# A change to a kernel

A Trainium2 kernel in raw Bass. Each change is traced through the code before it is run; then its result is given, and at the end why.

## The inputs

The reference program's inputs, by name, type and shape:

~~~text
x: float32 [64, 64, 1024]
itok_B_4_50: int32 [64]
itok_B_0_15: int32 [64]
L0_cond_A: float32 [64, 1024, 16]
L0_cond_B: float32 [64, 16, 1024]
L0_cond2_weights: float32 [16, 64, 64]
L0_ffn_W_base: float32 [1024, 1024]
L0_ffn_b_base: float32 [1024]
L0_ffn_W_router: float32 [8, 1024]
L0_ffn_A_stack: float32 [8, 16, 1024]
L0_ffn_B_stack: float32 [8, 1024, 16]
~~~

## The kernel

This version passes the check below. Parts that the changes do not touch are left out, as marked.

~~~python
from contextlib import ExitStack
import concourse.bass as bass
import numpy as np
from concourse import mybir
F32 = mybir.dt.float32
F32R = mybir.dt.float32r
I32 = mybir.dt.int32
U32 = mybir.dt.uint32
ALU = mybir.AluOpType
ACT = mybir.ActivationFunctionType
P = 128
NS, C, L = 64, 64, 1024
R = 16
E = 8
NT = NS * C // P
SPT = P // C
GS = P // R
NG = NS // GS
TPG = NT // NG
KC = L // P
Q = L // 4
# ... lines 22 to 32 stand in the diff
TALL = P + 1 + E
SMALL = TALL + P + STK
DCOLS = 2 * NCE + 6 * Q + NCE
KCOLS = 5 * Q
def constants():
    def cos(n):
        return np.cos(2 * np.pi * (n % L) / L)
    def sin(n):
        s = np.sin(2 * np.pi * (n % L) / L)
        return np.where(n % H == 0, 0.0, s)
    i = np.arange(P)
    even = np.concatenate([2 * i, H - 2 * i])
    odd = np.concatenate([2 * i + 1, H - 1 - 2 * i])
    l = np.arange(Q)[:, None]
    ce = np.zeros((Q, NCE))
# ... lines 48 to 55 left out
    mid = np.zeros((P, NCE))
    mid[0, :Q] = np.rint(cos(Q * even))
# ... lines 58 to 60 left out
    dft = np.concatenate([*chunks(ce), *chunks(se), *chunks(co), *chunks(so), mid], axis=1)
    c = np.arange(Q)
    wt = np.full((P, 1), 2.0 / L)
# ... lines 64 to 67 left out
    q = np.zeros((P, Q))
    q[0] = 2.0 / L * np.rint(cos(Q * d_even))
    back = np.concatenate([w0 * cos(fe * d_even), wt * cos(fo * d_even),
                           w0 * cos(fe * d_odd), wt * cos(fo * d_odd), q], axis=1)
    small = np.zeros((P, SMALL))
# ... lines 73 to 80 stand in the diff
          dft, back, small, out):
    with ExitStack() as ctx:
        def sb(name, shape, dt=F32):
            return ctx.enter_context(nc.sbuf_tensor(name, shape, dt))
        y2_d = [nc.dram_tensor(f"y2_d{u}", (P * 2 * L, 1), F32, kind="Internal").ap() for u in range(U)]
        const = sb("const", [P, SMALL])
# ... lines 87 to 95 stand in the diff
        bs_hi = sb("bs_hi", [P, L], F32R)
        bs_lo = sb("bs_lo", [P, L], F32R)
        back_hi = sb("back_hi", [P, 5, Q], F32R)
# ... lines 99 to 104 stand in the diff
    ident, mask, repeat, rowbase, iota8 = v["ident"], v["mask"], v["repeat"], v["rowbase"], v["iota8"]
    ids, bias, dft_m = v["ids"], v["bias"], v["dft_m"]
    wt_hi, wt_lo, aw = v["wt_hi"], v["wt_lo"], v["aw"]
    bs_hi, bs_lo, back_hi, back_lo = v["bs_hi"], v["bs_lo"], v["back_hi"], v["back_lo"]
    with ExitStack() as ctx:
        def sb(name, shape, dt=F32):
            return ctx.enter_context(nc.sbuf_tensor(name, shape, dt))
        def ps(name, cols):
            return ctx.enter_context(nc.psum_tensor(name, [P, cols], F32))
        def sem(name):
# ... lines 115 to 121 stand in the diff
        sq = turn[:, :].rearrange("p (a b h r) -> p a b h r", a=2, b=2, h=2)
# ... lines 123 to 130 stand in the diff
        corr0 = [sb(f"corr0_{k}", [P, 1]) for k in range(2)]
        rolled = [sb(f"rolled{n}", [P, L]) for n in range(RB)]
        val = sb("val", [P, 8])
        idx = sb("idx", [P, 8], U32)
        is_mid = sb("is_mid", [P, 2])
        not_mid = sb("not_mid", [P, 2])
        part = sb("part", [P, 2])
# ... lines 138 to 144 stand in the diff
        ex_inv = sb("ex_inv", [P, 1])
        weight = sb("weight", [P, NSEL + 1])
        rval = sb("rval", [P, 8])
        ridx = sb("ridx", [P, 8], U32)
        ridx_f = sb("ridx_f", [P, 2])
        rneg = sb("rneg", [P, 1])
# ... lines 151 to 156 left out
        ht_hi = sb("ht_hi", [P, P], F32R)
        ht_lo = sb("ht_lo", [P, P], F32R)
        x2_hi = sb("x2_hi", [P, KC, P], F32R)
        x2_lo = sb("x2_lo", [P, KC, P], F32R)
        r1 = sb("r1", [P, L])
        a_raw = r1[:, :].rearrange("p (s j r) -> p s j r", s=GS, j=KC)
        at = r1
        r2 = sb("r2", [P, 2 * (H + 1)])
        a_perm = r2[:, 0:L].rearrange("p (j c) -> p j c", j=KC)
        ft = r2[:, 0:L].rearrange("p (k c) -> p k c", k=KC)
# ... lines 167 to 170 left out
        bt = sb("bt", [P, KC, P])
        g_hi = sb("g_hi", [P, 2, L], F32R)
        g_lo = sb("g_lo", [P, 2, L], F32R)
# ... lines 174 to 181 stand in the diff
        back_in = sem("back_in")
        st_in = sem("st_in")
        bias_in = sem("bias_in")
        w_in = [sem(f"w_in{n}") for n in range(RB)]
# ... lines 186 to 192 stand in the diff
        out_saved = [sem(f"out_saved{n}") for n in range(NROW)]
        bst_side = sem("bst_side")
        st_ps = sem("st_ps")
# ... lines 196 to 221 left out
        x2_mm = sem("x2_mm")
        h_mm = sem("h_mm")
        ht_mm = sem("ht_mm")
        out_mm = sem("out_mm")
        xt_out = sem("xt_out")
# ... lines 227 to 229 left out
        y_free = sem("y_free")
# ... lines 231 to 233 left out
        ht_h = sem("ht_h")
# ... lines 235 to 239 left out
        top_step = sem("top_step")
        w_step = sem("w_step")
        sum_step = sem("sum_step")
        r_step = sem("r_step")
        hc_out = sem("hc_out")
        ht_l = sem("ht_l")
# ... lines 246 to 251 left out
        TOPS, RS, FS = 15, 9, 6
        SUMS = NSEL + 1
# ... lines 254 to 258 left out
        def has_attn(s):
            return s < NT
        def has(t):
            return 0 <= t < NT
        def has_group(g):
            return g < NG
        def adapter_loads(u, i):
            return (i * (U // 2) + u // 2 + 1) * 48
        def load_w(eng, m):
            if m >= RB:
                eng.wait_ge(w_ps, m - RB + 1)
            eng.dma_start(rolled[m % RB][:, :], v["w_base"].rearrange("(m p) i -> m p i", p=P)[m]
                          ).then_inc(w_in[m % RB], 16)
        def w_at(m):
            return t_ps if m in (0, 2, 3) else o_ps
        @blk.sync
        def _(sp):
# ... lines 276 to 279 left out
            def sample_id(n, most):
                return sp.value_load(ids[0:1, bass.ds(n, 1)], min_val=0, max_val=most)
            def load_a(g):
                for s in range(GS):
                    n = sample_id(g * GS + s, NS - 1)
                    if s == 0 and g > 0:
                        sp.wait_ge(g_h, 2 * g)
                        sp.wait_ge(g_lo_at, g)
                        sp.wait_ge(f1, 3 * g)
                    sp.dma_start(a_dst[:, s, :], a_src[bass.ds(n, 1)].rearrange("o p f -> (o p) f")
                                 ).then_inc(a_in, 16)
            def load_b(g, dst=b_raw):
                for s in range(GS):
                    n = sample_id(g * GS + s, NS - 1)
                    if s == 0 and g > 0:
                        sp.wait_ge(ft_ps, g + 1)
                    sp.dma_start(dst[s * R:(s + 1) * R, :],
                                 v["ad_b"][bass.ds(n, 1)].rearrange("o r l -> (o r) l")).then_inc(b_in, 16)
            def load_row(t):
                n = t % NROW
                if t >= NROW:
                    sp.wait_ge(out_saved[n], t // NROW * 16)
                elif t == 1:
                    sp.wait_ge(st_ps, 2)
                elif t == 2:
                    sp.wait_ge(bt_ps, 1)
                sp.dma_start(row[n][:, :], x_t[t]).then_inc(row_in[n], 16)
            def load_adapter(t, u, i):
                if u == 0:
                    sp.wait_ge(g_h, 2 * i + 2)
                    sp.wait_ge(g_lo_at, i + 1)
                    sp.wait_ge(g_lo_sp, i + 1)
                if t >= 2:
                    sp.wait_ge(y_mm, t - 1)
                k = u % 2
                for n, src in enumerate((g_hi, g_lo, g_hi)):
# ... lines 316 to 335 stand in the diff
                    load_b(i + 1)
                t = s - LAG
# ... lines 338 to 343 stand in the diff
            load_a(0)
            load_row(0)
            sp.wait_ge(bst_side, 1)
            load_b(0, row[2])
# ... lines 348 to 354 stand in the diff
            load_a(1)
            slots(slot)
            for n in range(NROW):
                sp.wait_ge(out_saved[n], 16 * len(range(n, NT, NROW)))
        @blk.tensor
        def _(pe):
            def three(dst, pairs, start, stop):
                n, last = 0, None
                todo = [(a, b) for (ah, al), (bh, bl) in pairs for a, b in ((ah, bh), (ah, bl), (al, bh))]
                for a, b in todo:
                    last = pe.matmul(dst, a, b, start=start and n == 0, stop=stop and n == len(todo) - 1)
                    n += 1
                return last
            def transposed(dst, chunks):
                for n, src in enumerate(chunks):
                    last = pe.transpose(dst[:, n * P:(n + 1) * P], src, ident)
                return last
            def a_transposed(g):
                pe.wait_ge(a_side, g + 1)
                transposed(x_ps, [a_perm[:, j, :] for j in range(KC)]).then_inc(at_ps, 1)
            def fold_transposed(g):
                pe.wait_ge(f2, 5 * g + 5)
                transposed(x_ps, [fold2[:, j // 2, (j % 2) * P:(j % 2 + 1) * P] for j in range(KC)]
                           ).then_inc(ft_ps, 1)
# ... lines 379 to 393 stand in the diff
                mm(od[:, 0:Q], 2, sines + 2 * Q, Q, start=True)
                mm(od[:, 0:Q], 3, sines + 3 * Q, Q)
                mm(od[:, Q:2 * Q], 6, sines + 4 * Q, Q)
                mm(od[:, Q:2 * Q], 7, sines + 5 * Q, Q, stop=True).then_inc(sp_ps, 1)
            def b_transposed(g, src=b_raw, dst=x_ps):
                pe.wait_ge(b_in, (g + 1) * 16 * GS)
                transposed(dst, [src[:, j * P:(j + 1) * P] for j in range(KC)]).then_inc(bt_ps, 1)
            def x_transposed(s, half):
                rows = row[s % NROW]
                if half == 0:
                    pe.wait_ge(row_in[s % NROW], (s // NROW + 1) * 16)
                    if s > 0:
                        pe.wait_ge(y_free, s)
                for c in range(4 * half, 4 * half + 4):
                    last = pe.transpose(t_ps[:, c * P:(c + 1) * P], rows[:, c * P:(c + 1) * P], ident)
                last.then_inc(xt_ps, 1)
# ... lines 410 to 422 stand in the diff
                pe.matmul(s_ps, repeat, bx, start=True, stop=True).then_inc(s_mm, 1)
            def spectrum(s, u, i):
                pe.wait_ge(adapter_in[u % 2], adapter_loads(u, i))
                pe.wait_ge(s_lo, s + 1)
                pe.wait_ge(xt_out, 2 * s + 2)
                for c in range(KC):
                    last = pe.matmul(t_ps[:, c * P:(c + 1) * P], adapter[u % 2][:, L + c * P:L + (c + 1) * P],
                                     s_t[:, :], start=True, stop=True)
                last.then_inc(spec_mm, 1)
            def adapter_out(s, u):
                pe.wait_ge(sq_out, s + 1)
                for h in range(2):
                    last = pe.matmul(t_ps[:, h * 512:(h + 1) * 512], s_t[:, :],
# ... lines 436 to 441 stand in the diff
                    return (eo_hi[:, n, :], eo_lo[:, n, :]), (back_hi[:, n, :], back_lo[:, n, :])
                three(c_ps[:, 0:Q], [pair(2), pair(3)], True, True)
                three(c_ps[:, Q:2 * Q], [pair(0), pair(1)], True, False)
                pe.matmul(c_ps[:, Q:2 * Q], eo_hi[:, 4, :], back_hi[:, 4, :], start=False, stop=False)
# ... lines 446 to 456 stand in the diff
            def project(t):
                if t > 0:
                    pe.wait_ge(ht_l, t)
                for c in range(KC):
                    if c % 4 == 0:
                        pe.wait_ge(x2_f, 2 * t + 1 + c // 4)
                    last = pe.matmul(h_ps[:, 0:HW], x2[:, c, :], aw[:, c, :], start=c == 0, stop=c == KC - 1)
                last.then_inc(h_mm, 1)
            def h_transposed(t):
                pe.wait_ge(hc_out, t + 1)
                pe.transpose(ht_ps, hc, ident).then_inc(ht_mm, 1)
# ... lines 468 to 476 left out
            def experts(t):
                pe.wait_ge(ht_l, t + 1)
                for h in range(2):
                    cols = slice(h * 512, (h + 1) * 512)
                    last = three(o_ps[:, cols], [((ht_hi[:, :], ht_lo[:, :]), (bs_hi[:, cols], bs_lo[:, cols]))],
                                 False, True)
                last.then_inc(out_mm, 1)
            def w_transposed(m):
                pe.wait_ge(w_in[m % RB], 16 * (m // RB + 1))
                pe.wait_ge(*((st_out, 1), (bs_l, 1), (w_l, 1), (w_l, 3), (bt_out, 1), (w_l, 5), (w_l, 6),
                             (w_l, 7))[m])
                transposed(w_at(m), [rolled[m % RB][:, j * P:(j + 1) * P] for j in range(KC)]).then_inc(w_ps, 1)
            def slot(s, u, i):
                t, m, g = s - LAG, s - LAG + 1, i + 1
                attn, ffn, prep = has_attn(s), has(t), has_group(g)
                if ffn:
                    project(t)
# ... lines 494 to 509 stand in the diff
                        a_spectrum(g, False)
                    if c == 4 and attn:
# ... lines 512 to 515 left out
                        b_transposed(g)
                    if c == 6 and u == 1 and prep:
# ... lines 518 to 523 stand in the diff
                    experts(t)
                if has(m):
# ... lines 526 to 535 left out
                if attn:
                    correlation(s)
            pe.wait_ge(small_in, 32)
            pe.wait_ge(st_in, 48)
            for k in range(KC):
                at0 = (k // 3) * 512 + (k % 3) * HW
                dst = t_ps[:, at0:at0 + HW] if k < 6 else c_ps[:, (k - 6) * HW:(k - 5) * HW]
                pe.transpose(dst[:, 0:P], a_st[:, k * P:(k + 1) * P], ident)
                last = pe.transpose(dst[:, P:HW], r_st[0:E, k * P:(k + 1) * P], ident[0:E, 0:E])
            last.then_inc(st_ps, 1)
            pe.wait_ge(bst_side, 1)
            transposed(o_ps, [a_perm[:, j, :] for j in range(KC)]).then_inc(st_ps, 1)
# ... lines 548 to 550 left out
            w_transposed(2)
            fold_transposed(0)
# ... lines 553 to 559 stand in the diff
            x_transposed(0, 0)
            x_transposed(0, 1)
# ... lines 562 to 569 left out
        def _(act):
            def copy(dst, src):
                return act.activation(dst, src, ACT.Copy)
# ... lines 573 to 583 left out
            def a_out(g):
                act.wait_ge(at_ps, g + 1)
                act.wait_ge(a_side, g + 1)
                for b in range(2):
                    copy(at[:, :].rearrange("q (p j) -> q j p", j=KC)[:, 4 * b:4 * b + 4, :],
                         x_ps[:, b * 512:(b + 1) * 512].rearrange("q (j p) -> q j p", j=4)).then_inc(at_out, 1)
            def fold_out(g):
                act.wait_ge(ft_ps, g + 1)
                copy(r2[:, 0:L], x_ps[:, :]).then_inc(ft_out, 1)
            def a_high(g, u, i):
# ... lines 594 to 596 left out
                copy(g_hi[:, 0, :], at[:, :]).then_inc(g_h, 1)
            def spectrum_high(g):
                act.wait_ge(sp_ps, g + 1)
                copy(g_hi[:, 1, :], x_ps[:, :]).then_inc(g_h, 1)
            def b_out(g, src=x_ps):
                act.wait_ge(bt_ps, g + 1)
                copy(bt[:, :, :].rearrange("p k c -> p (k c)"), src[:, :]).then_inc(bt_out, 1)
            def w_high(m):
                act.wait_ge(w_ps, m + 1)
                copy(wt_hi[:, :, m * P:(m + 1) * P],
                     w_at(m)[:, :].rearrange("p (k o) -> p k o", k=KC)).then_inc(w_h, 1)
            def x_out(s, t):
                for h in range(2):
                    act.wait_ge(xt_ps, 2 * s + 1 + h)
                    if h == 0 and has(t):
                        act.wait_ge(h_mm, t + 1)
                    elif h == 0 and s > 0:
                        act.wait_ge(fold_step, FS * s)
                    act.activation(xt[:, 4 * h:4 * h + 4, :].rearrange("p k c -> p (k c)"),
                                   t_ps[:, h * 512:(h + 1) * 512], ACT.Copy).then_inc(xt_out, 1)
            def stack_high(s):
                act.wait_ge(s_mm, s + 1)
                if s > 0:
                    act.wait_ge(y_mm, s)
                act.activation(s_t[:, :], s_ps, ACT.Copy).then_inc(s_hi, 1)
# ... lines 622 to 627 stand in the diff
                        act.wait_ge(w_step, 2 * last)
                    act.activation(ex[:, :], val[:, 0:NSEL + 1], ACT.Exp, bias=neg_max[:, :],
                                   accum_out=ex_sum[:, :]).then_inc(exp_out, 1)
                if has(t):
# ... lines 632 to 646 stand in the diff
                    a_high(g, u, i)
                if attn:
                    act.wait_ge(spec_mm, s + 1)
                    act.activation(turn[:, :], t_ps[:, :], ACT.Square).then_inc(sq_out, 1)
                if s == 0:
                    w_high(KC - 2)
# ... lines 653 to 656 left out
                if attn:
                    act.wait_ge(y_mm, s + 1)
                    if s > 0:
# ... lines 660 to 670 stand in the diff
                        act.wait_ge(eo_l, s)
                    act.activation(eo_hi[:, :, :].rearrange("p a r -> p (a r)"),
                                   eo[:, :, :].rearrange("p a r -> p (a r)"), ACT.Copy).then_inc(eo_h, 1)
                if s == 0:
                    w_high(KC - 1)
# ... lines 676 to 679 left out
                if has(m):
                    for h in range(2):
                        act.wait_ge(x2_mm, 2 * m + 1 + h)
                        act.activation(x2[:, 4 * h:4 * h + 4, :].rearrange("p k r -> p (k r)"),
                                       x_ps[:, h * 512:(h + 1) * 512], ACT.Copy).then_inc(x2_f, 1)
                        act.activation(x2_hi[:, 4 * h:4 * h + 4, :].rearrange("p k r -> p (k r)"),
                                       x_ps[:, h * 512:(h + 1) * 512], ACT.Copy).then_inc(x2_h, 1)
                if u == 3 and has_group(g + 1):
                    a_beside(g + 1)
            act.dma_start(v["const"][:, 0:TALL], v["small"][:, 0:TALL]).then_inc(small_in, 16)
            act.dma_start(row[2][:, :].rearrange("p (e f) -> p e f", e=E),
# ... lines 691 to 697 stand in the diff
            for m in range(1, RB):
                load_w(act, m)
            act.wait_ge(st_ps, 1)
            copy(aw[:, 0:3, :], t_ps[:, 0:3 * HW].rearrange("p (k c) -> p k c", k=3))
            copy(aw[:, 3:6, :], t_ps[:, 512:512 + 3 * HW].rearrange("p (k c) -> p k c", k=3)).then_inc(st_out, 1)
            copy(aw[:, 6:8, :], c_ps[:, 0:2 * HW].rearrange("p (k c) -> p k c", k=2)).then_inc(st_out, 1)
            act.wait_ge(st_ps, 2)
# ... lines 705 to 711 stand in the diff
                          ).then_inc(bias_in, 16)
            w_high(0)
# ... lines 714 to 724 left out
            x_out(0, -LAG)
# ... lines 726 to 731 left out
        def _(dve):
            def low(dst, src, hi):
                return dve.tensor_tensor(dst, src, hi.bitcast(F32), ALU.subtract)
            def top_delays(s, k):
                n = [TOPS * s]
                def step(ins, wait=True):
                    ins.then_inc(top_step, 1)
                    n[0] = n[0] + 1
                    if wait:
                        dve.wait_ge(top_step, n[0])
                corr = c_ps[:, :]
# ... lines 743 to 745 left out
                step(dve.max(val[:, :], corr), False)
                dve.wait_ge(top_step, n[0])
# ... lines 748 to 761 stand in the diff
                step(dve.scalar_tensor_tensor(val[:, 3:5], is_mid[:, :], val[:, 2:3], part[:, :],
                                              ALU.mult, ALU.add), False)
                step(dve.tensor_copy(val[:, 5:6], corr0[k][:, :]), False)
            def weights(s):
# ... lines 766 to 768 left out
                if s > 0:
                    dve.wait_ge(sum_step, SUMS * s)
                dve.tensor_scalar(weight[:, :], ex[:, :], ex_inv[:, :], None, ALU.mult).then_inc(w_step, 1)
                dve.wait_ge(w_step, 2 * s + 2)
            def add_y(s):
                rows = row[s % NROW]
# ... lines 775 to 801 stand in the diff
                step(dve.tensor_scalar(comb[:, 0, :], iota8, ridx_f[:, 0:1], rp[:, 0:1], ALU.is_equal, ALU.mult),
                     False)
                step(dve.tensor_scalar(comb[:, 1, :], iota8, ridx_f[:, 1:2], rp[:, 1:2], ALU.is_equal, ALU.mult))
                step(dve.tensor_tensor(combine[:, :], comb[:, 0, :], comb[:, 1, :], ALU.add))
                dve.tensor_tensor(hc.rearrange("p (e r) -> p e r", e=E),
                                  h_ps[:, 0:P].rearrange("p (e r) -> p e r", e=E),
                                  combine[:, :].unsqueeze(2).broadcast_to([P, E, R]), ALU.mult
                                  ).then_inc(hc_out, 1)
            def bx_masked(s):
                dve.wait_ge(bx_mm, s + 1)
                dve.tensor_tensor(bx, bx_ps, mask, ALU.mult).then_inc(bx_out, 1)
            def stack_low(s):
                dve.wait_ge(s_hi, s + 1)
                low(s_t[2 * TR:STK, :], s_ps[2 * TR:STK, :], s_t[2 * TR:STK, :]).then_inc(s_lo, 1)
            def spectrum_low(g):
                dve.wait_ge(g_h, 2 * g + 2)
                low(g_lo[:, 1, :], x_ps[:, :], g_hi[:, 1, :]).then_inc(g_lo_sp, 1)
            def w_low(m):
                dve.wait_ge(w_h, m + 1)
                low(wt_lo[:, :, m * P:(m + 1) * P],
                    w_at(m)[:, :].rearrange("p (k o) -> p k o", k=KC),
# ... lines 823 to 853 stand in the diff
                if has(t):
                    rows = row[t % NROW]
                    dve.wait_ge(out_mm, t + 1)
                    dve.wait_ge(biased, t + 1)
                    dve.tensor_tensor(rows[:, :], o_ps[:, :], rows[:, :], ALU.add).then_inc(out_add, 1)
                if has(m):
                    for h in range(2):
                        dve.wait_ge(x2_h, 2 * m + 1 + h)
                        low(x2_lo[:, 4 * h:4 * h + 4, :].rearrange("p k r -> p (k r)"),
                            x_ps[:, h * 512:(h + 1) * 512],
                            x2_hi[:, 4 * h:4 * h + 4, :].rearrange("p k r -> p (k r)")).then_inc(x2_l, 1)
            dve.wait_ge(st_out, 3)
            low(bs_lo[:, :].rearrange("q (p j) -> q j p", j=KC), o_ps[:, :].rearrange("q (j p) -> q j p", j=KC),
                bs_hi[:, :].rearrange("q (p j) -> q j p", j=KC)).then_inc(bs_l, 1)
# ... lines 868 to 870 left out
            low(back_lo[:, :, :].rearrange("p a c -> p (a c)"), y[:, :],
                back_hi[:, 0:4, :].rearrange("p a c -> p (a c)")).then_inc(back_l, 1)
            w_low(3)
            spectrum_low(0)
            w_low(4)
            bx_masked(0)
            stack_low(0)
            w_low(5)
# ... lines 879 to 886 stand in the diff
                fwd, rev = at[:, 1:H], at[:, L - 1:H:-1]
                pool.tensor_tensor(fold1[:, 0, 1:H], fwd, rev, ALU.add).then_inc(f1, 1)
                pool.tensor_tensor(fold1[:, 1, 1:H], fwd, rev, ALU.subtract).then_inc(f1, 1)
                pool.tensor_copy(fold1[:, 0, 0:H + 1:H], at[:, 0:H + 1:H]).then_inc(f1, 1)
# ... lines 891 to 894 left out
                pool.tensor_tensor(fold2[:, 0, :], s[:, 0:Q], s[:, H:Q:-1], ALU.add).then_inc(f2, 1)
                pool.tensor_tensor(fold2[:, 1, :], s[:, 0:Q], s[:, H:Q:-1], ALU.subtract).then_inc(f2, 1)
                pool.tensor_tensor(fold2[:, 2, 1:Q], d[:, 1:Q], d[:, H - 1:Q:-1], ALU.subtract).then_inc(f2, 1)
                pool.tensor_tensor(fold2[:, 3, 1:Q], d[:, 1:Q], d[:, H - 1:Q:-1], ALU.add).then_inc(f2, 1)
                pool.tensor_copy(fold2[:, 2:4, 0:1], fold1[:, :, Q:Q + 1]).then_inc(f2, 1)
            def a_low(g):
                pool.wait_ge(g_h, 2 * g + 1)
                pool.tensor_tensor(g_lo[:, 0, :], at[:, :], g_hi[:, 0, :].bitcast(F32), ALU.subtract
                                   ).then_inc(g_lo_at, 1)
            def bias_added(t):
# ... lines 905 to 922 stand in the diff
                    ins.then_inc(fold_step, 1)
                    n[0] = n[0] + 1
                    if wait:
                        pool.wait_ge(fold_step, n[0])
# ... lines 927 to 930 left out
                step(pool.tensor_tensor(eo[0:1, 4, :], sq[0:1, 0, 1, 0, :], sq[0:1, 0, 1, 1, :], ALU.add), False)
                pool.wait_ge(fold_step, n[0])
                step(pool.memset(sq[0:1, 0, 1, :, :], 0.0))
                for a in range(2):
                    step(pool.tensor_tensor(pw[a], pw[a], sq[:, a, 1, :, :].rearrange("p h r -> p (h r)"),
                                            ALU.add), a == 1)
                both = turn[:, :].rearrange("p (a b c) -> p a b c", a=2, b=2)[:, :, 0, :]
                step(pool.tensor_tensor(eo[:, 0:2, :], both[:, :, 0:P], both[:, :, P:2 * P], ALU.add), False)
# ... lines 939 to 950 stand in the diff
                    a_low(g)
            folds(0)
# ... lines 953 to 957 left out
def kernel(**inputs):
# ... lines 959 to 961 left out
    arrays = {f"in_{name}": np.ascontiguousarray(inputs[name]) for name in _INS}
# ... lines 963 to 965 left out
    args.append(nc.dram_tensor("out", (NS, C, L), F32, kind="ExternalOutput").ap())
    build(nc, *args)
    return run(nc, [arrays], core_ids=[0]).results[0]["out"]
~~~

## The check

Each version is built for the chip and then run in the instruction-level simulator with its race detector on. The run must end, and the outputs must be finite and agree with the reference within bounds. A version can fail by a data race, a semaphore race, a deadlock, NaN or inf, wrong values, a read of memory that it has not written, or a refusal by the build. The simulator fills memory that was never written with NaN and refuses most reads of bytes that still belong to an earlier tile.

## Change 1, to the kernel above

~~~diff
--- before.py
+++ after.py
@@ -22,11 +22,13 @@
 H = L // 2
 TR = SPT * R
 STK = 3 * TR
+BG = P // TR
 HW = E * R + E
 NCE = Q + 2
 LAG = 3
 U = 4
 NROW = 5
+NMIX = 3
 RB = 3
 NSEL = 5
 LORA_SCALE = 2.0
@@ -73,8 +75,8 @@
     small[:, :P] = np.eye(P)
     small[:, P] = np.arange(P) * 2 * L + 1
     small[:, P + 1:TALL] = np.arange(E)
-    small[:TR, TALL:TALL + P] = (np.arange(TR)[:, None] // R) == (np.arange(P)[None, :] // C)
-    small[:TR, TALL + P:] = np.tile(np.eye(TR), 3)
+    small[:, TALL:TALL + P] = (np.arange(P)[:, None] % TR // R) == (np.arange(P)[None, :] // C)
+    small[:, TALL + P:] = np.tile(np.eye(TR), (BG, 3))
     return {"dft": dft.astype(np.float32), "back": back.astype(np.float32),
             "small": small.astype(np.float32)}
 def build(nc, x, attn_ids, mix_ids, ad_a, ad_b, mix_w, w_base, b_base, w_router, a_stack, b_stack,
@@ -87,9 +89,8 @@
         ident = const[:, 0:P]
         rowbase = const[:, P:P + 1]
         iota8 = const[:, P + 1:TALL]
-        mask = const[0:TR, TALL:TALL + P]
-        repeat = const[0:TR, TALL + P:SMALL]
-        ids = const[TR:TR + 1, TALL:TALL + 2 * NS].bitcast(I32)
+        mask = const[:, TALL:TALL + P]
+        repeat = const[:, TALL + P:SMALL]
         wt_hi = sb("wt_hi", [P, KC, L], F32R)
         wt_lo = sb("wt_lo", [P, KC, L], F32R)
         aw = sb("aw", [P, KC, HW])
@@ -99,6 +100,7 @@
         back_lo = sb("back_lo", [P, 4, Q], F32R)
         bias = sb("bias", [P, L])
         dft_m = sb("dft_m", [P, DCOLS])
+        ids = dft_m[TR:TR + 1, DCOLS - NCE:DCOLS - NCE + 2 * NS].bitcast(I32)
         tiles(nc, locals())
 def tiles(nc, v):
     x, out, y2_d = v["x"], v["out"], v["y2_d"]
@@ -115,7 +117,8 @@
             return ctx.enter_context(nc.semaphore(name))
         row = [sb(f"row{n}", [P, L]) for n in range(NROW)]
         adapter = [sb(f"adapter{k}", [STK, 2 * L], F32R) for k in range(2)]
-        mix = [sb(f"mix{u}", [P, P]) for u in range(U)]
+        mix = [sb(f"mix{n}", [P, P]) for n in range(NMIX)]
+        hc = sb("hc", [P, P])[:, :]
         turn = sb("turn", [P, L])
         xt = turn[:, :].rearrange("p (k c) -> p k c", k=KC)
         x2 = turn[:, :].rearrange("p (k r) -> p k r", k=KC)
@@ -123,8 +126,7 @@
         pw = [turn[:, a * 2 * 2 * P:a * 2 * 2 * P + 2 * P] for a in range(2)]
         s_t = sb("s_t", [STK, P], F32R)
         eo = sb("eo", [P, 5, P])
-        bx = eo[0:TR, 0, :]
-        hc = eo[:, 1, :]
+        bx = eo[:, 0, :]
         eo_hi = sb("eo_hi", [P, 5, P], F32R)
         eo_lo = sb("eo_lo", [P, 5, P], F32R)
         y = sb("y", [P, L])
@@ -138,7 +140,7 @@
         in_even = sb("in_even", [P, 3])
         delay = sb("delay", [P, NSEL])
         mirror = sb("mirror", [P, 3])
-        off = sb("off", [P, NSEL], U32)
+        off = [sb(f"off{k}", [P, NSEL], U32) for k in range(2)]
         neg_max = sb("neg_max", [P, 1])
         ex = sb("ex", [P, NSEL + 1])
         ex_sum = sb("ex_sum", [P, 1])
@@ -174,8 +176,8 @@
         t_ps, x_ps, o_ps = ps("t_ps", L), ps("x_ps", L), ps("o_ps", L)
         h_ps, c_ps = ps("h_ps", 512), ps("c_ps", 512)
         ht_ps = h_ps[:, 256:256 + P]
-        bx_ps = c_ps[0:TR, P:2 * P]
-        s_ps = c_ps[0:STK, 0:P]
+        bx_ps = t_ps[:, 0:P]
+        s_ps = t_ps[0:STK, 512:512 + P]
         small_in = sem("small_in")
         ids_in = sem("ids_in")
         dft_in = sem("dft_in")
@@ -186,7 +188,7 @@
         a_in = sem("a_in")
         b_in = sem("b_in")
         row_in = [sem(f"row_in{n}") for n in range(NROW)]
-        mix_in = [sem(f"mix_in{u}") for u in range(U)]
+        mix_in = [sem(f"mix_in{n}") for n in range(NMIX)]
         adapter_in = [sem(f"adapter_in{k}") for k in range(2)]
         y_saved = sem("y_saved")
         rolled_in = [sem(f"rolled_in{n}") for n in range(RB)]
@@ -316,20 +318,20 @@
                     sp.dma_start(adapter[k][n * TR:(n + 1) * TR, :].bitcast(F32),
                                  src[u * TR:(u + 1) * TR, :, :].bitcast(F32).rearrange("p a l -> p (a l)")
                                  ).then_inc(adapter_in[k], 16)
-            def load_mix(t, u):
-                if t >= U:
-                    sp.wait_ge(x2_mm, 2 * (t - U) + 2)
+            def load_mix(t):
+                if t >= NMIX:
+                    sp.wait_ge(x2_mm, 2 * (t - NMIX) + 2)
+                to = mix[t % NMIX]
                 for b in range(SPT):
                     n = sample_id(t * SPT + b + NS, v["mix_w"].shape[0] - 1)
-                    sp.dma_start(mix[u][b * C:(b + 1) * C, b * C:(b + 1) * C],
+                    sp.dma_start(to[b * C:(b + 1) * C, b * C:(b + 1) * C],
                                  v["mix_w"][bass.ds(n, 1)].rearrange("o c d -> (o c) d")
-                                 ).then_inc(mix_in[u], 16)
+                                 ).then_inc(mix_in[t % NMIX], 16)
             def slot(s, u, i):
                 un, in_ = (u + 1) % U, i + (u + 1) // U
                 if has_attn(s + 1):
                     load_adapter(s + 1, un, in_)
                     load_row(s + 1)
-                    load_mix(s + 1, un)
                 if u == 3 and has_group(i + 2):
                     load_a(i + 2)
                 if u == 1 and has_group(i + 1):
@@ -338,6 +340,8 @@
                 if has(t):
                     sp.wait_ge(out_add, t + 1)
                     sp.dma_start(out_t[t], row[t % NROW][:, :]).then_inc(out_saved[t % NROW], 16)
+                if has_attn(s + 1):
+                    load_mix(s + 1)
             sp.dma_start(ids[0:1, 0:NS], v["attn_ids"].rearrange("(o n) -> o n", o=1)).then_inc(ids_in, 16)
             sp.dma_start(ids[0:1, NS:2 * NS], v["mix_ids"].rearrange("(o n) -> o n", o=1)).then_inc(ids_in, 16)
             sp.wait_ge(ids_in, 32)
@@ -348,7 +352,7 @@
             for m in range(RB, KC - 2):
                 load_w(sp, m)
             sp.wait_ge(cleared, 1)
-            load_mix(0, 0)
+            load_mix(0)
             load_adapter(0, 0, 0)
             for m in range(KC - 2, KC):
                 load_w(sp, m)
@@ -379,15 +383,15 @@
             def a_spectrum(g, odd):
                 if not odd:
                     pe.wait_ge(ft_out, g + 1)
-                def mm(dst, c, at0, width, start=False, stop=False):
-                    return pe.matmul(dst, ft[:, c, :], dft_m[:, at0:at0 + width], start=start, stop=stop,
+                def mm(dst, c, at0, width, start=False, stop=False, rows=P):
+                    return pe.matmul(dst, ft[0:rows, c, :], dft_m[0:rows, at0:at0 + width], start=start, stop=stop,
                                      skip_group_check=True)
                 ev, od = x_ps[:, 0:512], x_ps[:, 512:1024]
                 sines = 2 * NCE
                 if not odd:
                     mm(ev[:, 0:NCE], 0, 0, NCE, start=True)
                     mm(ev[:, 0:NCE], 1, NCE, NCE)
-                    mm(ev[:, 0:NCE], 4, DCOLS - NCE, NCE)
+                    mm(ev[:, 0:NCE], 4, DCOLS - NCE, NCE, rows=TR)
                     mm(ev[:, Q:2 * Q], 4, sines, Q)
                     mm(ev[:, Q:2 * Q], 5, sines + Q, Q, stop=True)
                     return
@@ -410,13 +414,12 @@
             def b_times_x(s, u, i):
                 if u == 0:
                     pe.wait_ge(bt_out, i + 1)
-                if s > 0:
-                    pe.wait_ge(top_step, TOPS * (s - 1) + 2)
                 for c in range(KC):
                     if c % 4 == 0:
                         pe.wait_ge(xt_out, 2 * s + 1 + c // 4)
-                    last = pe.matmul(bx_ps, bt[:, c, u * TR:(u + 1) * TR], xt[:, c, :],
-                                     start=c == 0, stop=c == KC - 1)
+                    q = c % BG
+                    last = pe.matmul(bx_ps[q * TR:(q + 1) * TR, :], bt[:, c, u * TR:(u + 1) * TR], xt[:, c, :],
+                                     start=c < BG, stop=c >= KC - BG)
                 last.then_inc(bx_mm, 1)
             def bx_repeated(s):
                 pe.wait_ge(bx_out, s + 1)
@@ -436,6 +439,8 @@
                                      adapter[u % 2][:, h * 512:(h + 1) * 512], start=True, stop=True)
                 last.then_inc(y_mm, 1)
             def correlation(s):
+                if s > 0:
+                    pe.wait_ge(top_step, TOPS * (s - 1) + 2)
                 pe.wait_ge(eo_h, s + 1)
                 pe.wait_ge(eo_l, s + 1)
                 def pair(n):
@@ -446,11 +451,10 @@
                 pe.matmul(c_ps[:, Q:2 * Q], eo_lo[:, 4, :], back_hi[:, 4, :], start=False, stop=True
                           ).then_inc(corr_mm, 1)
             def mixed(t):
-                u = t % U
-                pe.wait_ge(mix_in[u], (t // U + 1) * 32)
+                pe.wait_ge(mix_in[t % NMIX], (t // NMIX + 1) * 32)
                 pe.wait_ge(sum_step, SUMS * t + SUMS)
                 for c in range(KC):
-                    last = pe.matmul(x_ps[:, c * P:(c + 1) * P], row[t % NROW][:, c * P:(c + 1) * P], mix[u][:, :],
+                    last = pe.matmul(x_ps[:, c * P:(c + 1) * P], row[t % NROW][:, c * P:(c + 1) * P], mix[t % NMIX][:, :],
                                      start=True, stop=True)
                     if c % 4 == 3:
                         last.then_inc(x2_mm, 1)
@@ -494,16 +498,15 @@
                 for c in range(KC):
                     if ffn:
                         base(t, c)
-                    if c < 2 and attn and s > 0:
-                        x_transposed(s, c)
+                    if c == 0 and attn and s > 0:
+                        x_transposed(s, 0)
+                        x_transposed(s, 1)
                     if c == 2 and attn and s > 0:
                         b_times_x(s, u, i)
                     if c == 2 and u in (0, 2) and prep and ffn:
                         pe.wait_ge(x2_l, 2 * t + 2)
                     if c == (6 if s == 0 else 2) and u == 0 and prep:
                         a_transposed(g)
-                    if c == 3 and ffn:
-                        h_transposed(t)
                     if c == 3 and attn and s > 0:
                         bx_repeated(s)
                     if c == 3 and u == 2 and prep:
@@ -518,6 +521,8 @@
                         fold_transposed(g)
                     if c == 5 and attn:
                         adapter_out(s, u)
+                    if c == 5 and ffn:
+                        h_transposed(t)
                     if s == 0 and c in (4, 5):
                         w_transposed(KC - 6 + c)
                 if ffn:
@@ -553,7 +558,7 @@
             pe.wait_ge(w_l, 2)
             b_transposed(0, row[2], o_ps)
             w_transposed(3)
-            pe.wait_ge(dft_in, 16)
+            pe.wait_ge(dft_in, 32)
             a_spectrum(0, False)
             a_spectrum(0, True)
             pe.wait_ge(w_l, 4)
@@ -622,6 +627,8 @@
             def slot(s, u, i):
                 t, m, last, g = s - LAG, s - LAG + 1, s - 1, i + 1
                 attn, prep = has_attn(s), has_group(g)
+                if attn and s > 0:
+                    x_out(s, t)
                 if has(last):
                     act.wait_ge(top_step, TOPS * last + TOPS)
                     if last > 0:
@@ -632,15 +639,8 @@
                     act.wait_ge(r_step, RS * t + 3)
                     act.activation(rex[:, :], rval[:, 0:2], ACT.Exp, bias=rneg[:, :],
                                    accum_out=rsum[:, :]).then_inc(rexp_out, 1)
-                if attn and s > 0:
-                    x_out(s, t)
                 if prep and u == 0 and s > 0:
                     a_out(g)
-                if has(t):
-                    act.wait_ge(ht_mm, t + 1)
-                    if t > 0:
-                        act.wait_ge(out_mm, t)
-                    act.activation(ht_hi[:, :], ht_ps, ACT.Copy).then_inc(ht_h, 1)
                 if attn and s > 0:
                     stack_high(s)
                 if prep and u == 2:
@@ -660,11 +660,17 @@
                         act.wait_ge(sum_step, SUMS * (s - 1) + 1)
                         act.wait_ge(y_saved, 32 * s)
                     act.activation(y[:, :], t_ps[:, :], ACT.Copy).then_inc(y_out, 1)
+                if has(t):
+                    act.wait_ge(ht_mm, t + 1)
+                    if t > 0:
+                        act.wait_ge(out_mm, t)
+                    act.activation(ht_hi[:, :], ht_ps, ACT.Copy).then_inc(ht_h, 1)
+                if attn:
                     act.wait_ge(y_out, s + 1)
-                    act.activation(t_ps[:, :], y[:, :], ACT.Square, accum_out=corr0[u % 2][:, :]).then_inc(y_free, 1)
                     y2 = y2_d[u].rearrange("(p l) o -> p (l o)", p=P)
                     for h in range(2):
                         act.dma_start(y2[:, h * L:(h + 1) * L], y[:, :]).then_inc(y_saved, 16)
+                    act.activation(t_ps[:, :], y[:, :], ACT.Square, accum_out=corr0[u % 2][:, :]).then_inc(y_free, 1)
                     act.wait_ge(fold_step, FS * s + FS)
                     if s > 0:
                         act.wait_ge(corr_mm, s)
@@ -691,7 +697,7 @@
                           v["b_stack"].rearrange("e (p j) r -> p e (j r)", p=P)).then_inc(st_in, 16)
             act.dma_start(a_st[:, :], v["a_stack"].rearrange("e r d -> (e r) d")).then_inc(st_in, 16)
             act.dma_start(r_st[0:E, :], v["w_router"]).then_inc(st_in, 16)
-            act.dma_start(v["const"][0:TR, TALL:SMALL], v["small"][0:TR, TALL:SMALL]).then_inc(small_in, 16)
+            act.dma_start(v["const"][:, TALL:SMALL], v["small"][:, TALL:SMALL]).then_inc(small_in, 16)
             load_w(act, 0)
             act.wait_ge(st_in, 48)
             side_by_side(b_st).then_inc(bst_side, 1)
@@ -705,7 +711,8 @@
             copy(bs_hi[:, :].rearrange("q (p j) -> q j p", j=KC),
                  o_ps[:, :].rearrange("q (j p) -> q j p", j=KC)).then_inc(st_out, 1)
             a_beside(0)
-            act.dma_start(dft_m[:, :], v["dft"]).then_inc(dft_in, 16)
+            act.dma_start(dft_m[:, 0:DCOLS - NCE], v["dft"][:, 0:DCOLS - NCE]).then_inc(dft_in, 16)
+            act.dma_start(dft_m[0:TR, DCOLS - NCE:], v["dft"][0:TR, DCOLS - NCE:]).then_inc(dft_in, 16)
             act.dma_start(y[:, :], v["back"][:, 0:4 * Q]).then_inc(back_in, 16)
             act.dma_start(turn[:, 0:Q], v["back"][:, 4 * Q:5 * Q]).then_inc(back_in, 16)
             act.dma_start(bias[:, :], v["b_base"].rearrange("(o n) -> o n", o=1).broadcast_to([P, L])
@@ -748,14 +755,14 @@
                 step(dve.max_index(idx[:, :], val[:, :], corr))
                 step(dve.tensor_scalar(in_even[:, :], idx[:, 0:3], float(Q), 1.0 - H, ALU.is_ge, ALU.mult))
                 step(dve.scalar_tensor_tensor(delay[:, 0:3], idx[:, 0:3], 2.0, in_even[:, :], ALU.mult, ALU.add))
-                step(dve.tensor_scalar(off[:, 0:3], delay[:, 0:3], rowbase, None, ALU.add), False)
+                step(dve.tensor_scalar(off[k][:, 0:3], delay[:, 0:3], rowbase, None, ALU.add), False)
                 step(dve.tensor_scalar(is_mid[:, :], idx[:, 0:2], float(H - 1), None, ALU.is_equal), False)
                 step(dve.tensor_scalar(not_mid[:, :], idx[:, 0:2], float(H - 1), None, ALU.not_equal), False)
                 step(dve.tensor_scalar(mirror[:, :], delay[:, 0:3], -1.0, float(L - 2), ALU.mult, ALU.add))
                 step(dve.tensor_tensor(part[:, :], mirror[:, 0:2], not_mid[:, :], ALU.mult))
                 step(dve.scalar_tensor_tensor(delay[:, 3:5], is_mid[:, :], mirror[:, 2:3], part[:, :],
                                               ALU.mult, ALU.add))
-                step(dve.tensor_scalar(off[:, 3:5], delay[:, 3:5], rowbase, None, ALU.add), False)
+                step(dve.tensor_scalar(off[k][:, 3:5], delay[:, 3:5], rowbase, None, ALU.add), False)
                 step(dve.tensor_tensor(part[:, :], val[:, 0:2], not_mid[:, :], ALU.mult))
                 dve.wait_ge(y_free, s + 1)
                 step(dve.tensor_scalar(neg_max[:, :], val[:, 0:1], corr0[k][:, :], -1.0, ALU.max, ALU.mult), False)
@@ -775,27 +782,29 @@
                 dve.scalar_tensor_tensor(rows[:, :], y[:, :], weight[:, 5:6], rows[:, :],
                                          ALU.mult, ALU.add).then_inc(sum_step, 1)
             def add_rolled(s, n):
-                rows = row[s % NROW]
-                a_tile = (NSEL - 1 - n % RB) // RB + 1
-                dve.wait_ge(rolled_in[n % RB], 16 * (a_tile * s + n // RB + 1))
+                rows, at = row[s % NROW], NSEL * s + n
+                from_buffer = rolled[at % RB]
+                dve.wait_ge(rolled_in[at % RB], 16 * (at // RB + 1))
                 dve.wait_ge(sum_step, SUMS * s + n + 1)
-                dve.scalar_tensor_tensor(rows[:, :], rolled[n % RB][:, :], weight[:, n:n + 1], rows[:, :],
+                dve.scalar_tensor_tensor(rows[:, :], from_buffer[:, :], weight[:, n:n + 1], rows[:, :],
                                          ALU.mult, ALU.add).then_inc(sum_step, 1)
-            def router(t):
-                n = [RS * t]
+            def router(t, half):
+                n = [RS * t + 4 * half]
                 def step(ins, wait=True):
                     ins.then_inc(r_step, 1)
                     n[0] = n[0] + 1
                     if wait:
                         dve.wait_ge(r_step, n[0])
-                dve.wait_ge(h_mm, t + 1)
-                if t > 0:
-                    dve.wait_ge(hc_out, t)
-                step(dve.max(rval[:, :], h_ps[:, P:HW]), False)
-                dve.wait_ge(r_step, n[0])
-                step(dve.max_index(ridx[:, :], rval[:, :], h_ps[:, P:HW]), False)
-                step(dve.tensor_scalar(rneg[:, :], rval[:, 0:1], -1.0, None, ALU.mult), True)
-                step(dve.tensor_copy(ridx_f[:, :], ridx[:, 0:2]), False)
+                if half == 0:
+                    dve.wait_ge(h_mm, t + 1)
+                    if t > 0:
+                        dve.wait_ge(hc_out, t)
+                    step(dve.max(rval[:, :], h_ps[:, P:HW]), False)
+                    dve.wait_ge(r_step, n[0])
+                    step(dve.max_index(ridx[:, :], rval[:, :], h_ps[:, P:HW]), False)
+                    step(dve.tensor_scalar(rneg[:, :], rval[:, 0:1], -1.0, None, ALU.mult), True)
+                    step(dve.tensor_copy(ridx_f[:, :], ridx[:, 0:2]), False)
+                    return
                 dve.wait_ge(rexp_out, t + 1)
                 step(dve.reciprocal(rinv[:, :], rsum[:, :]))
                 step(dve.tensor_scalar(rp[:, :], rex[:, :], rinv[:, :], LORA_SCALE, ALU.mult, ALU.mult))
@@ -823,31 +832,37 @@
                     wt_hi[:, :, m * P:(m + 1) * P]).then_inc(w_l, 1)
             def slot(s, u, i):
                 t, m, last, g = s - LAG, s - LAG + 1, s - 1, i + 1
+                attn = has_attn(s)
                 if has(last):
                     top_delays(last, last % 2)
                 if has(t):
-                    router(t)
+                    router(t, 0)
+                if has(m):
+                    add_rolled(m, 3)
+                    add_rolled(m, 4)
+                if attn and s > 0:
+                    bx_masked(s)
                 if has(last):
                     weights(last)
                     add_y(last)
-                if has_attn(s) and s > 0:
-                    bx_masked(s)
-                if has(last):
-                    add_rolled(last, 0)
-                if has(t):
-                    dve.wait_ge(ht_h, t + 1)
-                    low(ht_lo[:, :], ht_ps, ht_hi[:, :]).then_inc(ht_l, 1)
-                if has_attn(s) and s > 0:
+                if attn and s > 0:
                     stack_low(s)
                 if s == 0:
                     w_low(KC - 2)
                     w_low(KC - 1)
+                if has(t):
+                    router(t, 1)
                 if has(last):
-                    for n in range(1, NSEL):
-                        if n == 2 and u == 2 and has_group(g):
-                            spectrum_low(g)
-                        add_rolled(last, n)
-                if has_attn(s):
+                    add_rolled(last, 0)
+                    if u == 2 and has_group(g):
+                        spectrum_low(g)
+                    add_rolled(last, 1)
+                if has(t):
+                    dve.wait_ge(ht_h, t + 1)
+                    low(ht_lo[:, :], ht_ps, ht_hi[:, :]).then_inc(ht_l, 1)
+                if has(last):
+                    add_rolled(last, 2)
+                if attn:
                     dve.wait_ge(eo_h, s + 1)
                     low(eo_lo[:, :, :].rearrange("p a r -> p (a r)"), eo[:, :, :].rearrange("p a r -> p (a r)"),
                         eo_hi[:, :, :].rearrange("p a r -> p (a r)")).then_inc(eo_l, 1)
@@ -879,8 +894,8 @@
             slots(slot)
         @blk.gpsimd
         def _(pool):
-            for u in range(U):
-                pool.memset(mix[u][:, :], 0.0)
+            for n in range(NMIX):
+                pool.memset(mix[n][:, :], 0.0)
             pool.memset(eo[:, 4, :], 0.0).then_inc(cleared, 1)
             def folds(g):
                 pool.wait_ge(at_out, 2 * g + 2)
@@ -905,18 +920,20 @@
                 rows = row[t % NROW]
                 pool.wait_ge(x2_mm, 2 * t + 2)
                 pool.tensor_tensor(rows[:, :], rows[:, :], bias[:, :], ALU.add).then_inc(biased, 1)
-            def gather(s, u):
-                pool.wait_ge(top_step, TOPS * s + 5)
-                pool.wait_ge(y_saved, 32 * (s + 1))
-                if s > 0:
-                    pool.wait_ge(sum_step, SUMS * s)
-                for n in range(NSEL):
-                    if n >= RB:
+            def gather(s, u, ns):
+                for n in ns:
+                    at = NSEL * s + n
+                    if n == 0:
+                        pool.wait_ge(top_step, TOPS * s + 5)
+                        pool.wait_ge(y_saved, 32 * (s + 1))
+                    if n == 3:
                         pool.wait_ge(top_step, TOPS * s + 11)
-                        pool.wait_ge(sum_step, SUMS * s + n - RB + 2)
-                    pool.indirect_dma_start(out=rolled[n % RB][:, :], out_offset=None, in_=y2_d[u],
-                                            in_offset=bass.IndirectOffsetOnAxis(ap=off[:, n:n + 1], axis=0)
-                                            ).then_inc(rolled_in[n % RB], 16)
+                    if at >= RB:
+                        added, of = (at - RB) // NSEL, (at - RB) % NSEL
+                        pool.wait_ge(sum_step, SUMS * added + of + 2)
+                    pool.indirect_dma_start(out=rolled[at % RB][:, :], out_offset=None, in_=y2_d[u],
+                                            in_offset=bass.IndirectOffsetOnAxis(ap=off[s % 2][:, n:n + 1], axis=0)
+                                            ).then_inc(rolled_in[at % RB], 16)
             def powers(s):
                 n = [FS * s]
                 def step(ins, wait=True):
@@ -939,12 +956,14 @@
                 step(pool.tensor_tensor(eo[:, 2:4, :], both[:, :, 0:P], both[:, :, P:2 * P], ALU.subtract), False)
             def slot(s, u, i):
                 t, last, g = s - LAG, s - 1, i + 1
+                if has(last):
+                    gather(last, (u - 1) % U, range(3))
                 if has(t):
                     bias_added(t)
-                if has(last):
-                    gather(last, (u - 1) % U)
                 if has_attn(s):
                     powers(s)
+                if has(last):
+                    gather(last, (u - 1) % U, range(3, NSEL))
                 if u == 0 and has_group(g):
                     folds(g)
                 if u == 2 and has_group(g):
~~~

### Trace

1. The hunks, in order.
- Constants: `BG` = 4, `NMIX` = 3; `mask` and `repeat` grow to 128 rows; `ids` moves to row 32 of `dft_m`.
- Buffers: three `mix`; `hc` gets its own tensor; `bx` spans 128 partitions; two `off`; `bx_ps` and `s_ps` move into the two banks of `t_ps`; three `mix_in`.
- SP: `load_mix` indexes by `t % NMIX` and moves to the end of the slot.
- PE: the `mid` matmul takes 32 rows; `b_times_x` spreads over four quadrants; the `top_step` wait moves to `correlation`; `mixed` is re-indexed; both `x_transposed` halves run at `c == 0`, `h_transposed` at `c == 5`; `dft_in` is awaited at 32.
- ACT: `x_out` comes first, the `ht_hi` copy follows the `y` copy, the Square follows the `y2` stores, the `const` load widens, the `dft` load splits.
- DVE: `off[k]`, a ring index `at`, `router` in two halves, adds 3 and 4 one slot later.
- Pool: three memsets; `gather` is split around `powers`.

2. Is `ids` overwritten or read as a constant? `DCOLS` = 2310, so `ids` holds row 32, columns 2052 to 2179. The first `dft` load stops at column 2051 and the second writes rows 0 to 31. The matmul with `rows=TR` reads rows 0 to 31 only. Two loads give `dft_in` = 32, the value awaited. The printed line fills only `mid[0, :Q]`; lines 58 to 60 are left out.

3. Does `b_times_x` accumulate correctly? Chunks 0 to 3 start at partitions 0, 32, 64, 96 with `start=True`; chunks 4 to 7 add to the same quadrants. Each output has 32 partitions and 128 columns. The Trainium skill, "PSUM — Partial Sum Buffer", states that a first matmul clears bits only in the quadrants it writes, so the four groups are independent. The Trainium skill, "TensorE: Matmul & The Clock Gate", lists 0, 32, 64 and 96 as tile positions. It also notes a hardware bug for quadrant 3 in its bus table, while reporting a measured 4×4 packing; the write at 96 remains the least settled operand.

4. Values. `mask[p, col]` is `p % 32 // 16 == col // 64`, the old mask repeated four times. `repeat` is 128 × 96, so `s_ps[j]` sums `bx` rows `j % 32 + 32q` over q, which restores the sum over eight chunks.

5. Is `t_ps` shared safely? In slot s:
- PE writes both banks after `y_free >= s`.
- The first `bx_ps` write (bank 0) waits `xt_out >= 2s+1`, the end of ACT's bank 0 copy; ACT's second copy reads bank 1.
- Chunk 4 waits `xt_out >= 2s+2`, so DVE's `bx_masked` read and the later `s_ps` write in bank 1 follow both copies.
- `bx_repeated` waits `bx_out`, `stack_high` waits `s_mm`, `stack_low` waits `s_hi`.
- `spectrum` overwrites both banks only after `s_lo >= s+1`.

No two engines meet in one bank.

6. The moved wait. Counting steps in `top_delays`: `max` 1, `max_index` 2, `off[:, 0:3]` 5, `off[:, 3:5]` 11, total 15 = `TOPS`. `correlation(s)` is now the only writer of `c_ps` in the loop and waits `15(s-1)+2`, past both printed reads.

7. `bx` and `hc`. `bx_masked(s)` writes `eo[:, 0, :]` after `bx_mm >= s+1`. PE issued those matmuls after `correlation(s-1)` had waited `eo_h` and `eo_l`, the last readers of `eo`. `powers(s)` overwrites it later; its opening waits are left out, and its input `sq` follows `spec_mm`, hence `s_mm`. `hc` is written by `router(t, 1)` before `hc_out` releases its first read. Its rewrite follows `h_mm >= t+1`, and matmuls complete in program order, so the transpose of t-1 is done.

8. Does `sum_step` keep its meaning? DVE order: slot 1 gives `add_y(0)` = 1 and adds 0 to 2 = 2, 3, 4; slot 2 gives adds 3, 4 = 5, 6, then `add_y(1)` = 7. The value `6s+n+2` still marks add n of tile s. `weights(1)` waits 6 before replacing `weight`, after adds 3 and 4 have read it. `mixed(m)` waits `6m+6`, reached in the same slot m+2; tile 31 reaches 192 in slot 33.

9. The `rolled` ring. Tile 0 uses buffers 0, 1, 2, 0, 1 and tile 1 uses 2, 0, 1, 2, 0. For `at` = 5, buffer 2 gets its second gather and DVE waits 32; the pool first waits `sum_step >= 4`, the add of `at` = 2. For `at` = 6 it waits 5, the add of `at` = 3. For `at` = 159, buffer 0 is awaited at 16 × 54 = 864. One DMA is in flight per semaphore. The first three gathers wait `top_step >= 5`, behind `correlation(0)`, which PE issues after `w_transposed(7)`, the last reader of the weights in `rolled`.

10. `off` and `y2_d`. `top_delays(2)` in slot 3 rewrites `off[0]`; DVE waited on the last gather of tile 0 in slot 2, at `add_rolled(0, 4)`. `y2_d[0]` is rewritten in slot 4, after ACT waits `sum_step >= 19`, beyond tile 0's 6.

11. `mix`. `load_mix(3)` in SP slot 2 waits `x2_mm >= 2`, the end of `mixed(0)`, the reader of `mix[0]`. `mixed(3)` waits `mix_in[0] >= 64`. SP stalls until the end of PE slot s, and its next loads serve tile s+2, which PE does not need before then. `cleared` precedes all `mix` loads in SP order.

12. `router`. Half 0 makes four steps and half 1 starts at `RS*t+4` with five, total 9. `ridx_f` is covered by the wait after `reciprocal`. In the `h_ps` bank, the order is `h_mm`, DVE reads, `hc_out`, `ht_mm`, `ht_h`, `ht_l`, and `project(t+1)` waits `ht_l`.

13. A cycle? Slot 5 (t = 2, m = 3, last = 4):
- ACT's `x_out` needs only PE's `project` and transposes, which rest on slot 4.
- DVE's adds (3, 3) and (3, 4) need gathers from pool slot 4, which waited on adds (3, 0) and (3, 1) of DVE slot 4.
- Pool's gathers (4, 1) and (4, 2) wait on those two adds; `powers(5)` follows.
- PE's `h_transposed` waits `router(2, 1)`, which follows `stack_low` and needs `rexp_out`, issued early on ACT.
- ACT's `y` copy waits `add_y(4)`, which needs only `exp_out`.
- `experts` waits `ht_l`, behind add (4, 1), already fed.

Every wait points backwards. The place of `spectrum_high` on ACT is left out; nothing printed on ACT in slot s waits on DVE work that follows `spectrum_low`.

14. Space. One `mix` (−512 B) pays for `hc` (+512 B), and the second `off` adds 20 B. The larger printed tensors add up to 207,556 B of about 212,992 B; lines 151 to 156 and 167 to 170 are left out, so the total cannot be formed.

15. Weighing. No printed line shows an unordered access, a miscount or a cycle. The riskiest new access is the write of `bx_ps` into the bank ACT has just read, closed by `pe.wait_ge(xt_out, 2 * s + 1 + c // 4)`. What remains possible is a build refusal, for the output at partition 96 or for 20 more bytes in a nearly full SBUF. The version is expected to pass.

Verdict before the run: it passes the check (chance of passing: 72 in 100).

### Result

The version passed the check. It also gave the right result on a Trainium2 chip.

## Why change 1 passed

A near version failed with a data race:

~~~text
PsumBankConflict: PSUM bank conflict (core 0): PE WRITE(h_ps) and the earlier DVE READ(h_ps) both use PSUM bank 6, partitions 0-31, and nothing orders them: the earlier instruction is DVE instruction #84 and engine PE is only synchronized with DVE instructions through #66.
Prior Instruction I-9318 : DVE MaxIndex wait:S[r_step]>=1 out=[dt.uint32@ridx_set:[[8, 128], [1, 8]]] in=[dt.float32@rval_set:[[8, 128], [1, 8]], dt.float32@h_ps_set+128:[[512, 128], [1, 8]]]  update:S[r_step]++1
[cut]
~~~

From that version to this one:

~~~diff
--- before.py
+++ after.py
@@ -177,6 +177,6 @@
         h_ps, c_ps = ps("h_ps", 512), ps("c_ps", 512)
         ht_ps = h_ps[:, 256:256 + P]
-        bx_ps = h_ps[:, 384:384 + P]
-        s_ps = h_ps[0:STK, 384:384 + P]
+        bx_ps = t_ps[:, 0:P]
+        s_ps = t_ps[0:STK, 512:512 + P]
         small_in = sem("small_in")
         ids_in = sem("ids_in")
~~~

The most exposed choice is the PSUM home of `bx_ps` and `s_ps`. The Trainium skill, "PSUM — Partial Sum Buffer", states that two engines on one bank and quadrant collide even at disjoint columns.

In `t_ps` every hand-over has a wait. PE writes `bx_ps` after `pe.wait_ge(xt_out, 2 * s + 1 + c // 4)`. DVE reads it after `bx_mm`, when both ACT copies are done. `s_ps` is written after `bx_out`. `spectrum` overwrites both banks after `pe.wait_ge(s_lo, s + 1)`.

The near version put both in columns 384 to 511 of the one-bank `h_ps` that `router(t, 0)` reads at `h_ps[:, P:HW]`. The message names that read: I-9318, `MaxIndex`, at `h_ps_set+128`, waiting `r_step>=1`, hence t = 0, slot 3. The PE write is cut off. It is likely the first matmul of `b_times_x(3)`, into partitions 0-31, whose one printed wait in that slot (`xt_out`; `bt_out` is awaited only at `u == 0`) comes from ACT and does not reach DVE's router.

The same `max_index` stands in the passing version. There the next printed PE write to `h_ps` is `h_transposed`, behind `pe.wait_ge(hc_out, t + 1)`. In the old kernel the two buffers lived in `c_ps`, guarded by the `top_step` wait that this change moves to `correlation`. The near version on a chip: not run.

The trace in hindsight. The forecast was right. Step 5 decided it by ordering each engine's turn in both banks of `t_ps`; step 12 closed `h_ps`, the bank the near version broke. Step 13 was too strong in two places, though its verdict stands. `add_y(4)` does not need only `exp_out`: `weights(4)` also waits `sum_step >= 24`, and `bx_masked(5)` stands before it on DVE. ACT does wait, indirectly, on DVE work that follows `spectrum_low`: its `x2` copies wait `x2_mm` from `mixed(m)`, which under `if has(m)` comes after `experts(t)` on PE, and `experts(t)` waits `ht_l`. So `spectrum_high` must come before those copies on ACT.

The build and the right result on the chip settle the two doubts of steps 3, 14 and 15: the matmul output at partition 96 and SBUF space. Among the steps that rested on left-out lines: 2 (the rest of `mid`), 6 (the other reads of `c_ps`), 7 (the opening waits of `powers`), 9 (the place of the prologue's `w_transposed` calls), 13 (the place of `spectrum_high` and of the call of `mixed`) and 14 (the SBUF total).

To carry over. When a PSUM view moves into a tensor that is already in use, list every engine that touches that bank and quadrant, in the same loop trip and from one trip to the next, whatever the columns, and find a wait between each neighbouring pair of engines.
